# A change to a kernel

A Trainium2 kernel in raw Bass. Each change is traced through the code before it is run; then its result is given, and at the end why.

## The inputs

From the reference program:

~~~python
kernel_name = 'mk_gnn_resnorm_d2_gnn_r8_48f0ff'
~~~

The reference program's inputs, by name, type and shape:

~~~text
x: float32 [6250, 128]
src: int32 [206250]
dst: int32 [206250]
edge_attr_64: float32 [206250, 64]
L0_gnn_W_pre: float32 [320, 128]
L0_gnn_b_pre: float32 [128]
L0_gnn_W_post1: float32 [1664, 128]
L0_gnn_b_post1: float32 [128]
L0_gnn_W_post2: float32 [128, 128]
L0_gnn_b_post2: float32 [128]
L1_gnn_gcn_w: float32 [128, 128]
L1_gnn_gcn_b: float32 [128]
L1_gnn_gat_w: float32 [128, 256]
L1_gnn_att_src: float32 [2, 128]
L1_gnn_att_dst: float32 [2, 128]
L1_gnn_gat_b: float32 [128]
L1_gnn_ln_gamma: float32 [128]
L1_gnn_ln_beta: float32 [128]
~~~

## The kernel

This version passes the check below. Parts that the changes do not touch are left out, as marked.

~~~python
from contextlib import ExitStack
import concourse.bass as bass
from concourse import mybir
F32 = mybir.dt.float32
BF16 = mybir.dt.bfloat16
F16 = mybir.dt.float16
I32 = mybir.dt.int32
ALU = mybir.AluOpType
ACT = mybir.ActivationFunctionType
ds = bass.ds
N = 6250
E = 206250
NP = 6400
NB = NP // 128
CH = 512
# ... lines 16 to 19 left out
W = 32
# ... lines 21 to 41 left out
class Entry:
    def __init__(self, i, o):
        self.i, self.o = i, o
    def at(self, n=0):
        return self.i + (self.o + n)
    def slot(self, m):
        return self.o % m
    def uses(self, m, n=0):
        return (self.i + (self.o + m * (1 + n))) // m
# ... lines 51 to 67 left out
        self.eng, self.sem, self.n = eng, sem, 0
# ... lines 69 to 76 left out
def build(nc, d, out, upto=99):
    with ExitStack() as top:
        def sem(name):
            return top.enter_context(nc.semaphore(name))
        def sbt(stack, name, shape, dt=F32):
            return stack.enter_context(nc.sbuf_tensor(name, shape, dt))
# ... lines 83 to 98 left out
        TAB = dram("TAB", [NP, 130])
        ADT = dram("ADT", [NP, 2])
# ... lines 101 to 108 left out
        ones = sbt(top, "ones", [128, 128])
# ... lines 110 to 112 left out
        s_sync = sem("s_sync")
        s_pad = sem("s_pad")
        l_gw = sem("l_gw")
        with ExitStack() as ph:
# ... lines 117 to 180 left out
            def _(e):
# ... lines 182 to 185 left out
                e.memset(ones[:, :], 1.0).then_inc(p_c, 1)
# ... lines 187 to 211 left out
            def _(e):
                e.wait_ge(p_in, 48)
                e.wait_ge(p_c, 3)
                for b in range(NB):
# ... lines 216 to 222 left out
                    e.matmul(t[:, 128:256], ones[:, :], bpre[:, :], start=False, stop=True).then_inc(p_mm, 1)
                    if b == 0:
                        e.wait_ge(p_rw, 1)
                        for k in range(2):
                            n = (NPR, NCH)[k]
                            e.matmul(pb[k][:, 0:n], ones[0:1, :], rows[0:1, k, 0:n],
                                     start=True, stop=True).then_inc(p_bc, 1)
            @blk.scalar
            def _(e):
# ... lines 232 to 242 left out
                for b in range(NB):
# ... lines 244 to 247 left out
                    e.copy(stg[:, g % 2, b % 5, :], pw[b % 4][:, 0:256]).then_inc(p_ev, 1)
# ... lines 249 to 263 left out
            def _(e):
# ... lines 265 to 310 left out
                for j in range(TJ):
# ... lines 312 to 314 left out
                    ch(e.tensor_reduce(cols[:, 0:1], tmp[:, 0, 0:NPR], mybir.AxisListType.X, ALU.add))
# ... lines 316 to 320 left out
                    for k in range(2):
                        ch(e.tensor_tensor(tmp[:, 1, 0:NPR], tmp[:, 0, 0:NPR], ob[:, k, 0:NPR], ALU.mult))
                        ch.sync()
                        ch(e.tensor_reduce(cols[:, 1 + k:2 + k], tmp[:, 1, 0:NPR], mybir.AxisListType.X, ALU.add))
# ... lines 325 to 387 left out
def wait(e, s, v):
    if not isinstance(v, int) or v > 0:
        e.wait_ge(s, v)
# ... lines 391 to 395 left out
def wait_sync(e, s, v, pad):
    e.wait_ge(s, v)
    e.sem_inc(pad, 1)
def load_T(e, tb, k):
    return e.value_load(tb[0:1, TK + k:TK + k + 1], min_val=NCH - TLESS, max_val=TMAX - TLESS) + TLESS
def chunk_of(e, tb, j):
    return e.value_load(tb[0:1, ds(j.at(), 1)], min_val=0, max_val=NCH - 1)
def pair_of(e, tb, j):
    return e.value_load(tb[0:1, ds(j.at(), 1)], min_val=0, max_val=NCH - 2)
def wait_pair(e, s, j, n):
    if j.o % 2 == 0:
        e.wait_ge(s[j.slot(4) // 2], n * j.uses(4))
def base_of(e, tb, j):
    return e.value_load(tb[0:1, ds(j.at() + TMAX, 1)], min_val=0, max_val=N)
def phase_l0(nc, d, v):
    sbt, pst = v["sbt"], v["pst"]
    used = []
    def sem(name):
        used.append(nc.alloc_semaphore(name=name))
        return used[-1]
# ... lines 416 to 418 left out
    with ExitStack() as ph:
# ... lines 420 to 447 left out
        l_g = [v["sem"](f"l_g{k}") for k in range(4)]
# ... lines 449 to 453 left out
        s_a1 = sem("l_a1")
# ... lines 455 to 457 left out
        s_t1 = sem("l_t1")
# ... lines 459 to 469 left out
        s_sync = v["s_sync"]
# ... lines 471 to 473 left out
        def _(e):
# ... lines 475 to 478 left out
            def loads(j):
# ... lines 480 to 483 left out
                bases = base_of(e, tb, j), base_of(e, tb, o)
# ... lines 485 to 487 left out
                if not j.first(4):
                    wait_sync(e, l_g[k], 64 * j.uses(4, -1), s_sync)
                    wait_sync(e, l_g[k + 1], 64 * j.uses(4, -1), s_sync)
                e.dma_start(ms[:, two, :], d["meta"][ds(c, 2), :, 0:4].rearrange("a p s -> p a s")).then_inc(l_ms[r], 16)
                if not j.first(4):
                    wait_sync(e, s_p1, done, s_sync)
                e.dma_start(ZR[0:64, two, :].rearrange("p a n -> p (a n)"), d["eft"][:, ds(e0, 2 * CH)]).then_inc(l_in[r], 16)
                for h in range(2):
                    e.dma_start(WB[64:KW, k + h, :], Btab[ds(bases[h], W), :]).then_inc(l_in[r], 16)
                if not j.first(4):
                    wait_sync(e, s_zr, done, s_sync)
                e.dma_start(dstb[64:KW, two, :].rearrange("p a n -> p (a n)"),
                            DF[ds(e0, 2 * CH)].partition_broadcast(W)).then_inc(l_db[r], 16)
            def load_dst(j):
# ... lines 502 to 505 left out
                if not j.first(4):
                    wait_sync(e, s_oh, j.at(-2), s_sync)
                e.dma_start(md[:, k:k + 2, :], MD[ds(c, 2), :, 4:12].rearrange("a p s -> p a s")).then_inc(l_md[k // 2], 16)
# ... lines 509 to 523 left out
        def _(e):
# ... lines 525 to 530 left out
            def d1(j):
                k = j.slot(4)
                wait_pair(e, l_db, j, 16)
                e.tensor_scalar(ZR[64:KW, k, :], dstb[64:KW, k, :], baseF[64:KW, ds(j.at(), 1)], nid[64:KW, 0:1],
                                ALU.subtract, ALU.is_equal).then_inc(s_zr, 1)
            def d2(j):
                wait(e, s_p1, j.at(1))
                wait(e, l_g[j.slot(4)], 64 * j.uses(4))
                e.tensor_tensor(EE[:, j.slot(4), 1, :], Z[:, :],
                                G[:, j.slot(4), :, :].rearrange("p s f -> p (s f)"), ALU.add).then_inc(s_d2, 1)
            def hot(j):
# ... lines 542 to 545 left out
                e.scalar_tensor_tensor(oh[:, k, :, :], iotaW[:, 0:W].unsqueeze(1).to_broadcast([128, 8, W]),
                                       baseF[:, ds(j.at(), 1)],
                                       md[:, k, :].unsqueeze(2).to_broadcast([128, 8, W]),
                                       ALU.add, ALU.is_equal).then_inc(s_oh, 1)
            def d3(j):
# ... lines 551 to 555 left out
                e.tensor_tensor_scan(ST[:, q, 0, :], mm2[:, k // 2, 0, ds(k % 2 * CH, CH)], ET[q][:, :], ST[:, 1 - q, 0, CH - 1:CH],
                                     ALU.mult, ALU.max)
                e.tensor_tensor_scan(ST[:, q, 1, :], mm2[:, k // 2, 1, ds(k % 2 * CH, CH)], ET[q][:, :], ST[:, 1 - q, 1, CH - 1:CH],
# ... lines 559 to 562 left out
            def d4(j, S, n, lo, turn, s_out):
                b = kept(e, regs, j)
                wait(e, s_t1, turn)
                if not j.first(1):
                    wait(e, s_out, j.at())
                a = acc[:, lo:lo + n, ds(b, W)]
# ... lines 569 to 575 left out
        def _(e):
# ... lines 577 to 583 left out
            def half(j):
                k = j.slot(4)
                wait(e, s_oh, j.at(1))
                e.copy(ohb[:, k, :, :], oh[:, k, 0:4, :]).then_inc(s_a1, 1)
            def masks(j):
# ... lines 589 to 595 left out
                e.dma_start(mm2[:, r, :, :], MM[:, ds(c * CH, 2 * CH)].partition_broadcast(128)).then_inc(l_m[r], 16)
            def back(j, a):
                q = j.slot(2)
                wait(e, s_p3[a], j.at(1))
                e.copy(BS[:, q, a, :], BK[a][:, :]).then_inc(s_a2[a], 1)
# ... lines 601 to 604 left out
            def e1(j):
# ... lines 606 to 608 left out
                if not j.first(2):
                    wait(e, s_t1, j.at(-1))
                q = j.slot(2)
                p = slice(2 * q * W, (2 * q + 2) * W)
                e.copy(SN[p, q, :, :], SS[p, 0:256].rearrange("p (a n) -> p a n", a=2)).then_inc(s_e1, 1)
            def e2(j):
                wait(e, s_p4, j.at(1))
                wait(e, s_t1, j.at(1))
                q = j.slot(2)
                p = slice(2 * (1 - q) * W, 2 * (2 - q) * W)
                e.copy(SN[p, q, :, :], SX[p, 0:256].rearrange("p (a n) -> p a n", a=2)).then_inc(s_e2, 1)
            pipeline(e, T, U, D, [(5, e1), (2, a1), (2, masks), (3, half), (5, a2a), (5, a2b), (6, e2)])
        @blk.tensor
        def _(e):
# ... lines 623 to 659 left out
            def t1(j):
                turn(j)
                wait(e, s_a1, j.at(1))
                for s in range(4):
                    mm = e.matmul(TT[:, W * j.slot(2):W * j.slot(2) + W], onesb[:, :], ohb[:, j.slot(4), s, :], start=(s == 0), stop=(s == 3))
                mm.then_inc(s_t1, 1)
            def t2(j):
                if j.o >= -2:
# ... lines 668 to 670 left out
                    halves(j).then_inc(s_t1, 1)
# ... lines 672 to 692 left out
def steps(n, stages, before=None):
# ... lines 694 to 707 left out
def phase_n1(nc, d, v):
    sbt, pst = v["sbt"], v["pst"]
    used = []
    def sem(name):
        used.append(nc.alloc_semaphore(name=name))
        return used[-1]
    acc, ident, ones, dinv = v["acc"], v["ident"], v["ones"], v["dinv"]
# ... lines 715 to 717 left out
    with ExitStack() as ph:
# ... lines 719 to 814 left out
        def _(e):
# ... lines 816 to 834 left out
            ch(e.tensor_reduce(c2[:, 0:1], nt[:, 0, :], mybir.AxisListType.X, ALU.add))
            ch(e.tensor_tensor_scan(inc[:, :], ones[0:NB, :], nt[:, 0, :], 0.0, ALU.mult, ALU.add))
# ... lines 837 to 920 left out
        def _(e):
# ... lines 922 to 932 left out
            def h(g):
# ... lines 934 to 936 left out
                e.activation(hh[:, q, 0:n], hh[:, q, 0:n], ACT.Relu, bias=b1[:, 0:1])
# ... lines 938 to 940 left out
                e.activation(xb[:, q, 0:n], xt[:, g % 3, 0:n], ACT.Identity, bias=b2[:, 0:1], scale=2.0).then_inc(s_h, 1)
# ... lines 942 to 945 left out
            def k(g):
                c, n, _ = cols(g)
                e.wait_ge(s_s, g + 1)
                e.copy(acc[:, 1, c], XT[:, 0:n]).then_inc(s_k, 1)
# ... lines 950 to 1002 left out
def phase_sum(nc, d, v):
    sbt, pst = v["sbt"], v["pst"]
    used = []
    def sem(name):
        used.append(nc.alloc_semaphore(name=name))
        return used[-1]
    acc, ident, iotaW = v["acc"], v["ident"], v["iotaW"]
    XS, RPD, VL, WTD, tb, baseF = v["XS"], v["RPD"], v["VL"], v["WTD"], v["tb"], v["baseF"]
    s_sync, s_pool = v["s_sync"], v["s_pool"]
    with ExitStack() as ph:
# ... lines 1013 to 1031 left out
        S = [pst(ph, f"Sc{k}", [128, 512]) for k in range(2)]
# ... lines 1033 to 1035 left out
        before = rest[:, NB * DB:NB * DB + 4 * NR * RUN]
# ... lines 1037 to 1039 left out
        l_mt = [sem(f"c_mt{k}") for k in range(4)]
        l_g = [v["sem"](f"c_g{k}") for k in range(4)]
        l_r = v["sem"]("c_r")
# ... lines 1043 to 1073 left out
        def last_entries(e, X, f):
            with e.bass.Fori(JN, X, 4, engines=bass.OrderedEngineSet([e.engine])) as i:
# ... lines 1076 to 1080 left out
        def _(e):
# ... lines 1082 to 1091 left out
            def load(x):
                k = x.slot(4)
                c = e.value_load(tb[0:1, ds(nth(e, j0, x), 1)], min_val=0, max_val=NCH - 1)
                if not x.first(4):
                    wait_sync(e, l_g[k], 64 * x.uses(4, -1), s_sync)
                    wait_sync(e, s_oh, x.at(-3), s_sync)
                e.dma_start(meta[:, k, :], d["meta"][ds(c, 1), :, :].rearrange("a p s -> (a p) s")).then_inc(l_mt[k], 16)
# ... lines 1099 to 1108 left out
        def _(e):
# ... lines 1110 to 1115 left out
            def gather(x):
                k = x.slot(4)
                wait(e, l_mt[k], 16 * x.uses(4))
# ... lines 1119 to 1125 left out
            X = entries(e)
# ... lines 1127 to 1134 left out
            with e.bass.Fori(4, X, 4, engines=bass.OrderedEngineSet([e.engine])) as i:
# ... lines 1136 to 1138 left out
        def _(e):
# ... lines 1140 to 1151 left out
            ch(e.tensor_reduce(jf[:, 0:1], rc[0:1, 0, :], mybir.AxisListType.X, ALU.min))
# ... lines 1153 to 1161 left out
            ch(e.tensor_reduce(jf[:, 2:3], cf[:, :], mybir.AxisListType.X, ALU.add))
# ... lines 1163 to 1186 left out
            j0, X = entry0(e), entries(e)
            e.sem_inc(s_ot, 2)
            def pair(k, t, w):
                e.tensor_scalar(O1[:, k, t, :], iotaD[:, 0:128], VA[:, 1, t, ds(w, 1)], None, ALU.is_equal)
                return e.tensor_scalar(O2[:, k, t, :], iotaD[:, :], VA[:, 0, t, ds(w, 1)], None, ALU.is_equal)
            def total(at, k, n, added):
                wait(e, s_ap, n)
                wait(e, s_ad, added)
                a = acc[:, 1, ds(at, DB)]
                e.tensor_tensor(a, a, OT[k][:, 0:DB], ALU.add).then_inc(s_ot, 1)
            def onehot(x):
                k = x.slot(4)
                wait(e, l_mt[k], 16 * x.uses(4))
                if not x.first(4):
                    wait(e, s_mm, x.at(-3))
                e.scalar_tensor_tensor(oh[:, k, :, :], iotaW[:, 0:W].unsqueeze(1).to_broadcast([128, 4, W]),
                                       baseF[:, ds(nth(e, j0, x), 1)],
                                       meta[:, k, 4:8].unsqueeze(2).to_broadcast([128, 4, W]),
                                       ALU.add, ALU.is_equal).then_inc(s_oh, 1)
            def add(x):
                b = e.value_load(tb[0:1, ds(nth(e, j0, x) + TMAX, 1)], min_val=0, max_val=N)
# ... lines 1208 to 1210 left out
                a = acc[:, 1, ds(b, W)]
# ... lines 1212 to 1238 left out
            last_entries(e, X, entry)
            for o in range(3):
                add(Entry(X, o - 3))
            total((ND - 1) * DB, (ND - 1) % 2, ND + 2, X)
        @blk.scalar
        def _(e):
            e.sem_inc(s_ev, 2)
            for g in range(NR):
                e.wait_ge(s_vt, g + 1)
                for c in range(2):
                    e.copy(VA[:, c, :, g * 128:(g + 1) * 128],
                           TV[g % 2][:, c * 256:(c + 1) * 256].rearrange("p (t w) -> p t w", t=2)).then_inc(s_va, 1)
            def block(w0, k0, b, es):
                if b:
                    wait(e, s_ap, w0 // DW + 1)
                for j in range(DW):
                    w, q = w0 + j, (k0 + j) % 2
                    wait(e, s_pm, w + 1)
                    e.copy(C[b % 2][:, :, j * WD:(j + 1) * WD],
# ... lines 1258 to 1260 left out
        def _(e):
            e.sem_inc(s_ap, 2)
            e.wait_ge(s_jt, 1)
            X = entries(e)
# ... lines 1265 to 1270 left out
            def gathered(x):
                k, q = x.slot(4), x.slot(2)
                wait(e, s_oh, x.at(1))
                wait(e, l_g[k], 64 * x.uses(4))
# ... lines 1275 to 1313 left out
            last_entries(e, X, entry)
            for o in range(2):
                gathered(Entry(X, o - 2))
    recycle(nc, used)
def phase_gcn(nc, d, v):
    sem, sbt, pst = v["sem"], v["sbt"], v["pst"]
    acc, ident, ones, dinv = v["acc"], v["ident"], v["ones"], v["dinv"]
    TAB, ADT = v["TAB"], v["ADT"]
    NG = len(GROUPS)
    with ExitStack() as ph:
        gw, gwT, at, gb, w = v["gw"], v["gwT"], v["at"], v["gb"], v["l_gw"]
# ... lines 1325 to 1422 left out
                ch.raises(s_f1)
            def f2(g):
                c, n, nb = cols(g)
                q = g % 2
                e.wait_ge(s_rs, g + 1)
                ch(e.reciprocal(rs[:, q, 0:nb], rs[:, q, 0:nb]))
                ch.sync()
                for b in range(nb):
                    ch(e.scalar_tensor_tensor(tt[:, q, b, :], tt[:, q, b, :], mv[:, q, b, 0:1], gb[:, 1, :],
                                              ALU.subtract, ALU.mult))
                ch.sync()
                if g >= 2:
                    e.wait_ge(s_h, g - 1)
                for b in range(nb):
                    ch(e.scalar_tensor_tensor(zz[:, q, b, :], tt[:, q, b, :], rs[:, q, b:b + 1], gb[:, 2, :],
                                              ALU.mult, ALU.add))
                ch.raises(s_f2)
            def gg(g):
                c, n, nb = cols(g)
                q = g % 2
                e.wait_ge(s_ab, g + 1)
                AV = AB[:, 0:4 * nb].rearrange("p (b k) -> p b k", k=4)
                q = g % 4
                if g >= 4:
                    e.wait_ge(s_o[q], 32 * (g // 4))
                ch(e.tensor_copy(ts[:, q, 0:nb, 128:130], AV[:, :, 0:2]))
                ch(e.tensor_copy(adt[:, q, 0:nb, :], AV[:, :, 2:4]))
                e.wait_ge(s_lr, g + 1)
                for h in range(2):
                    ch(e.tensor_tensor(acc[0:1, 3 + h, c], lr[0:1, h, 0:n], LR[h][0:1, 0:n], ALU.max))
                ch.raises(s_g)
            def first(g):
                f1(g)
                if g == 0:
                    e.wait_ge(s_pv, 1)
                    ch(e.tensor_copy(vv[:, 0:2, :].rearrange("p k h -> p (k h)"), PV[:, :]))
                    ch.sync()
                    ch(e.tensor_tensor(vv[:, 2, :], vv[:, 0, :], vv[:, 1, :], ALU.add))
                    ch.raises(s_vv)
            steps(NG, [(1, f2), (0, first), (3, gg)])
        @blk.scalar
        def _(e):
            def r(g):
                nb = cols(g)[2]
                e.wait_ge(s_f1, g + 1)
                e.activation(rs[:, g % 2, 0:nb], rs[:, g % 2, 0:nb], ACT.Sqrt).then_inc(s_rs, 1)
            def h(g):
                nb, q = cols(g)[2], g % 2
                e.wait_ge(s_f2, g + 1)
                if g >= 4:
                    e.wait_ge(s_o[g % 4], 32 * (g // 4))
                    e.wait_ge(s_t, g - 3)
                e.activation(ts[:, g % 4, 0:nb, 0:128], zz[:, q, 0:nb, :], ACT.Silu).then_inc(s_h, 1)
            def c1(g):
                c, n, nb = cols(g)
                e.wait_ge(s_t, g + 1)
                for h in range(2):
                    i = e.copy(acc[:, 1 + h, c], HT[:, 0:n])
                i.then_inc(s_c1, 1)
            def scaled(g):
                _, n, _ = cols(g)
                e.wait_ge(s_ab, g + 1)
                if g >= 1:
                    e.wait_ge(s_g, g)
                for h in range(2):
                    i = e.mul(lr[0:1, h, 0:n], LR[h][0:1, 0:n], 0.2)
                i.then_inc(s_lr, 1)
            def store(g):
                c, n, nb = cols(g)
                q = g % 4
                e.wait_ge(s_g, g + 1)
                e.dma_start(TAB[c, :].rearrange("(b p) f -> p b f", p=128), ts[:, q, 0:nb, :]).then_inc(s_o[q], 16)
                e.dma_start(ADT[c, :].rearrange("(b p) f -> p b f", p=128), adt[:, q, 0:nb, :]).then_inc(s_o[q], 16)
            steps(NG, [(4, store), (2, c1), (1, h), (0, r), (3, scaled)])
            for k in range(4):
                e.wait_ge(s_o[k], 32 * len(range(k, NG, 4)))
def phase_gat(nc, d, v):
    sem, sbt, pst = v["sem"], v["sbt"], v["pst"]
    acc, baseF, tb, iotaW = v["acc"], v["baseF"], v["tb"], v["iotaW"]
    ident, ones, TAB, ADT = v["ident"], v["ones"], v["TAB"], v["ADT"]
# ... lines 1503 to 1512 stand in the diff
        EX = sbt(ph, "EX", [128, 2, 256])
        P = sbt(ph, "P", [128, 2, 256])
        lt = sbt(ph, "lt", [128, 2, 3])
        ln = sbt(ph, "ln", [1, 2, 2, 2 * W])
        df = sbt(ph, "df", [1, 2, 2 * W])
        sc = sbt(ph, "sc", [1, 4, 2 * W])
        nl = sbt(ph, "nl", [128, 2, 1])
        dsum = sbt(ph, "dsum", [128, 4, 1])
        neg = sbt(ph, "neg", [1, 1])
        zw = sbt(ph, "zw", [128, 128], BF16)
        zm = sbt(ph, "zm", [128, CH], BF16)
        MT = [pst(ph, f"MT{k}", [128, CH]) for k in range(2)]
        LT = pst(ph, "LT", [128, 512])
        NL = pst(ph, "NL", [128, 512])
        PT = [pst(ph, f"PT{k}", [128, CH]) for k in range(2)]
        SR = [pst(ph, f"SR{k}", [128, 512]) for k in range(2)]
        l_mt = [sem(f"g_mt{k}") for k in range(4)]
        l_g = [sem(f"g_g{k}") for k in range(8)]
        s_iob = sem("g_iob")
        s_nq = sem("g_nq")
        s_m = sem("g_m")
        s_t1 = sem("g_t1")
        s_mx = sem("g_mx")
        s_lt0 = sem("g_lt0")
        s_lt = sem("g_lt")
        s_a1 = sem("g_a1")
        s_t2 = sem("g_t2")
        s_ln = sem("g_ln")
        s_l1 = sem("g_l1")
        s_df = sem("g_df")
        s_st = sem("g_st")
        s_lk = sem("g_lk")
        s_sc = sem("g_sc")
        s_t3 = sem("g_t3")
        s_nl = sem("g_nl")
        s_ex = sem("g_ex")
        s_t4 = sem("g_t4")
        s_p = sem("g_p")
        s_t5 = sem("g_t5")
        s_u1 = sem("g_u1")
        s_u = sem("g_u")
        s_i = sem("g_i")
        s_pool = v["s_pool"]
        s_sync = v["s_sync"]
        blk = ph.enter_context(nc.Block())
        U, D = 8, 8
        @blk.sync
        def _(e):
            T = load_T(e, tb, 1)
            def load(j):
                if j.o % 2:
                    return
                k = j.slot(8)
# ... lines 1566 to 1576 stand in the diff
            T = load_T(e, tb, 1)
            def gather(j):
                k = j.slot(8)
                if j.o % 2 == 0:
                    wait(e, l_mt[k // 2], 48 * j.uses(8))
                if not j.first(8):
                    wait(e, s_t5, j.at(-7))
                e.sem_inc(s_pool, 1)
                for s in range(4):
                    e.indirect_dma_start(G[:, k, s, :], None, TAB,
                                         bass.IndirectOffsetOnAxis(ap=meta[:, k, s:s + 1], axis=0)).then_inc(l_g[k], 16)
            pipeline(e, T, U, D, [(0, gather)])
        @blk.vector
        def _(e):
            e.memset(zw[:, :], 0.0).then_inc(s_i, 1)
            e.memset(zm[:, :], 0.0).then_inc(s_i, 1)
            e.memset(neg[:, :], -1.0).then_inc(s_i, 1)
            e.tensor_tensor(i2[:, :], ident[:, 0:2 * W], ident[:, 2 * W:4 * W], ALU.add).then_inc(s_i, 1)
            T = load_T(e, tb, 1)
            base = {}
            regs = [e.alloc_register(f"g_base{k}") for k in range(8)]
            L = lambda b: acc[0:1, 3:5, ds(b, W)]
            UD = lambda b: ((slice(0, 128), acc[:, 1:3, ds(b, W)], 0), (slice(32, 33), acc[32:33, 3:5, ds(b, W)], 4 * W))
            sr = lambda j, p, o: SR[j.slot(2)][p, o:o + 2 * W].rearrange("p (n h) -> p h n", h=2)
            def window(j):
                q = j.slot(2)
                e.tensor_scalar(iob[:, q, :], iotaW[:, 0:W], baseF[:, ds(j.at(), 1)], None, ALU.add).then_inc(s_iob, 1)
            def outside(j):
                k, q = j.slot(8), j.slot(2)
                if j.o % 2 == 0:
                    wait(e, l_mt[k // 2], 48 * j.uses(8))
                wait(e, s_iob, j.at(1))
                e.tensor_tensor(neq[:, q, :, :], iob[:, q:q + 1, :].to_broadcast([128, 4, W]),
                                meta[:, k, 4:8].unsqueeze(2).to_broadcast([128, 4, W]),
                                ALU.not_equal).then_inc(s_nq, 1)
            def masked(j):
                k, q = j.slot(8), j.slot(2)
                wait(e, l_g[k], 64 * j.uses(8))
                wait(e, s_nq, j.at(1))
                for h in range(2):
                    i = e.scalar_tensor_tensor(M[:, q, :, :, h], neq[:, q, :, :], -BIG,
                                               G[:, k, :, 128 + h:129 + h].to_broadcast([128, 4, W]),
                                               ALU.mult, ALU.add)
                i.then_inc(s_m, 1)
# ... lines 1621 to 1631 stand in the diff
                e.scalar_tensor_tensor(lt[:, q, 2:3], lt[:, q, 1:2], 0.2, lt[:, q, 1:2], ALU.mult, ALU.max).then_inc(s_lt, 1)
            def new_max(j):
                q = j.slot(2)
                base[0] = keep(e, regs, j, base_of(e, tb, j))
                wait(e, s_t2, j.at(1))
                if not j.first(1):
                    wait(e, s_st, j.at())
                e.tensor_tensor(lr[:, q, :].rearrange("p (n h) -> p h n", h=2), L(base[0]),
                                LT[0:1, 0:2 * W].rearrange("p (n h) -> p h n", h=2), ALU.max).then_inc(s_l1, 1)
                wait(e, s_l1, j.at(1))
                e.tensor_tensor(ln[:, q, :, :], lr[:, q, :].unsqueeze(1).to_broadcast([1, 2, 2 * W]),
                                LT[0:1, 2 * W:4 * W].unsqueeze(1).to_broadcast([1, 2, 2 * W]), ALU.max).then_inc(s_ln, 1)
            def step_max(j):
                q = j.slot(2)
                wait(e, s_ln, j.at(1))
                e.tensor_tensor(df[:, q, :].rearrange("p (n h) -> p h n", h=2), L(base[0]),
                                ln[:, q, 0, :].rearrange("p (n h) -> p h n", h=2), ALU.subtract).then_inc(s_df, 1)
            def leak(j):
                q = j.slot(2)
                wait(e, s_a1, j.at(1))
                e.scalar_tensor_tensor(TE[:, q, :], TE[:, q, :], 0.2, TE[:, q, :], ALU.mult, ALU.max).then_inc(s_lk, 1)
            def rescale(j):
                base[1] = kept(e, regs, j)
                wait(e, s_t5, j.at(1))
                if not j.first(1):
                    wait(e, s_u, j.at())
                for p, a, o in UD(base[1]):
                    i = e.tensor_tensor(a, a, sr(j, p, 2 * W), ALU.mult)
                i.then_inc(s_u1, 1)
            def add(j):
                wait(e, s_u1, j.at(1))
                for p, a, o in UD(base[1]):
                    i = e.tensor_tensor(a, a, sr(j, p, o), ALU.add)
                i.then_inc(s_u, 1)
            pipeline(e, T, U, D, [(1, window), (7, rescale), (1, outside), (7, add), (1, masked), (2, highest),
                                  (3, leak), (2, score), (2, leak_score), (3, new_max), (3, step_max)])
        @blk.scalar
        def _(e):
            T = load_T(e, tb, 1)
            def a1(j):
                k, q = j.slot(8), j.slot(2)
# ... lines 1673 to 1679 stand in the diff
            def keep_max(j):
                b = base_of(e, tb, j)
                e.copy(acc[0:1, 3:5, ds(b, W)], ln[:, j.slot(2), 0, :].rearrange("p (n h) -> p h n", h=2)).then_inc(s_st, 1)
            def a3(j):
                q = j.slot(2)
                wait(e, s_t3, j.at(1))
                e.copy(nl[:, q, :], NL[:, 0:1]).then_inc(s_nl, 1)
                wait(e, s_lk, j.at(1))
                wait(e, s_nl, j.at(1))
                e.activation(EX[:, q, :], TE[:, q, :], ACT.Exp, bias=nl[:, q, 0:1],
                             accum_out=dsum[:, j.slot(4), :]).then_inc(s_ex, 1)
            def a4(j):
                q = j.slot(2)
                wait(e, s_t4, j.at(1))
                e.copy(P[:, q, :], PT[q][:, 0:256]).then_inc(s_p, 1)
            pipeline(e, T, U, D, [(5, a4), (4, a3), (2, a1), (3, a2), (3, keep_max)])
        @blk.tensor
        def _(e):
            e.wait_ge(s_i, 4)
            T = load_T(e, tb, 1)
            def warm(bank, n):
# ... lines 1701 to 1707 stand in the diff
                warm(MT[q], 2)
# ... lines 1709 to 1714 stand in the diff
                e.transpose(LT[0:1, 0:4 * W], lt[:, j.slot(2), 2:3], ident[:, :]).then_inc(s_t2, 1)
            def t3(j):
                wait(e, s_ln, j.at(1))
                e.matmul(NL[:, 0:1], ln[:, j.slot(2), :, :].rearrange("p s n -> p (s n)"), neg[:, :],
                         start=True, stop=True).then_inc(s_t3, 1)
            def t4(j):
                q = j.slot(2)
                wait(e, s_ex, j.at(1))
                warm(PT[q], 2)
                for s in range(2):
                    m = e.transpose(PT[q][:, s * 128:(s + 1) * 128], EX[:, q, s * 128:(s + 1) * 128], ident[:, :])
                m.then_inc(s_t4, 1)
            def t5(j):
                k, q = j.slot(8), j.slot(2)
                wait(e, s_p, j.at(1))
                if not j.first(2):
                    wait(e, s_u, j.at(-1))
                warm(SR[q], 2)
                e.matmul(SR[q][:, 2 * W:4 * W], ones[0:1, :], sc[:, j.slot(4), :], start=True, stop=True)
                e.matmul(SR[q][0:64, 4 * W:6 * W], dsum[:, j.slot(4), :].to_broadcast([128, 64]), i2[:, :],
                         start=True, stop=True)
                for s in range(4):
                    m = e.matmul(SR[q][:, 0:2 * W], G[:, k, s, 0:128], P[:, q, s * 2 * W:(s + 1) * 2 * W],
                                 start=(s == 0), stop=(s == 3))
                m.then_inc(s_t5, 1)
            pipeline(e, T, U, D, [(6, t5), (4, t4), (1, t1), (3, t3), (2, t2)])
def phase_n3(nc, d, v, out):
    sem, sbt, pst = v["sem"], v["sbt"], v["pst"]
    acc, ident, X1D = v["acc"], v["ident"], v["X1D"]
    NG, NB, R = len(GROUPS), NP // 128, 3
    with ExitStack() as ph:
        gw = sbt(ph, "gw3", [128, 256])
        gb = sbt(ph, "gb3", [128, 3, 128])
        x1 = sbt(ph, "x13", [128, R, 4, 128])
        tt = sbt(ph, "tt3", [128, R, 4, 128])
        tu = sbt(ph, "tu3", [128, R, 4, 128])
        zz = sbt(ph, "zz3", [128, R, 4, 128])
        yy = sbt(ph, "yy3", [128, R, 4, 128])
        oo = sbt(ph, "oo3", [128, R, 4, 128])
        dt = sbt(ph, "dt3", [2 * NB, 128])
        rd = sbt(ph, "rd", [128, 2 * NB])
        bn = sbt(ph, "bn3", [128, 4, 6])
        mv = sbt(ph, "mv3", [128, 2, R, 4, 2])
        rs = sbt(ph, "rs3", [128, 2, R, 4])
        nm = sbt(ph, "nm3", [128, R, 4])
        H = [[pst(ph, f"H{h}{k}", [128, 512]) for k in range(2)] for h in range(2)]
        DN = pst(ph, "DN", [128, 512])
        w = sem("o_w")
        s_den = sem("o_dn")
        s_td = sem("o_td")
        s_rd = sem("o_rd")
        s_x = [sem(f"o_x{k}") for k in range(R)]
        s_o = [sem(f"o_o{k}") for k in range(R)]
        s_mm = sem("o_mm")
        s_t = sem("o_t")
        s_a = sem("o_a")
        s_p = sem("o_p")
        s_f = [sem("o_f0"), sem("o_f1")]
        s_rs = [sem("o_r0"), sem("o_r1")]
        s_z = sem("o_z")
        s_h = sem("o_h")
        s_y = sem("o_y")
        s_n = sem("o_n")
        s_out = sem("o_out")
        s_v = sem("o_v")
        blk = ph.enter_context(nc.Block())
        def cols(g):
            o, n = GROUPS[g]
            return slice(o, o + n), n, n // 128
        def scale(g, h, b):
            col = h * NB + GROUPS[g][0] // 128 + b
            return rd[:, col:col + 1]
        @blk.sync
        def _(e):
            for h in range(2):
                e.dma_start(dt[h * NB:(h + 1) * NB, :], acc[32:33, 3 + h, :].rearrange("o (b p) -> o b p", p=128)).then_inc(s_den, 16)
            e.dma_start(gw[:, :], d["gatw"]).then_inc(w, 16)
            for k, t in enumerate(("gatb", "gamma", "beta")):
                e.dma_start(gb[:, k, :], d[t].partition_broadcast(128)).then_inc(w, 16)
            def load(g):
# ... lines 1795 to 1901 left out
        def _(e):
            e.wait_ge(s_rd, 1)
            def head1(g):
# ... lines 1905 to 1908 left out
                for b in range(nb):
                    m = e.activation(tu[:, q, b, :], H[1][g % 2][:, b * 128:(b + 1) * 128], ACT.Identity, scale=scale(g, 1, b))
# ... lines 1911 to 1921 left out
            def last(g):
# ... lines 1923 to 1926 left out
                for b in range(nb):
                    m = e.activation(oo[:, q, b, :], yy[:, q, b, :], ACT.Identity, bias=nm[:, q, b:b + 1],
# ... lines 1929 to 1978 left out
~~~

## The check

Each version is built for the chip and then run in the instruction-level simulator with its race detector on. The run must end, and the outputs must be finite and agree with the reference within bounds. A version can fail by a data race, a semaphore race, a deadlock, NaN or inf, wrong values, a read of memory that it has not written, or a refusal by the build. The simulator fills memory that was never written with NaN and refuses most reads of bytes that still belong to an earlier tile. The race detector takes semaphore waits and drains, with what follows from them, as order. Queue order serves between TensorE's matmuls and transposes, except in the row-tile case below; on another engine it does not order a compute instruction's write after an earlier compute instruction's read, whatever the distance. It also counts as data races, when nothing orders them, two engines on one PSUM bank and 32-partition quadrant, reads included; two matmuls from different row tiles of one tiling mode into one bank and quadrant; and two Pool instructions in which different Q7 cores both read or both write the same 16 partitions, the cores being counted from each operand's start partition. A wait on an engine's compute instruction covers its earlier compute instructions. Most reads of SBUF or PSUM bytes last written under another tensor's name are refused, padding included.

## Change 1, to the kernel above

~~~diff
--- before.py
+++ after.py
@@ -1503,10 +1503,11 @@
     with ExitStack() as ph:
         meta = sbt(ph, "metat", [128, 8, 12], I32)
         G = sbt(ph, "Gt", [128, 8, 4, 130])
-        ad = sbt(ph, "ad", [128, 8, 1])
+        ad = sbt(ph, "ad", [1, 8, 2, 2 * W])
         iob = sbt(ph, "iobt", [128, 2, W])
         neq = sbt(ph, "neqt", [128, 2, 4, W])
         M = sbt(ph, "M", [128, 2, 4, W, 2])
+        adc = sbt(ph, "adc", [128, 2, 1])
         i2 = sbt(ph, "i2", [128, 2 * W])
         lr = sbt(ph, "lrt", [1, 2, 2 * W])
         TE = sbt(ph, "TE", [128, 2, 256])
@@ -1566,11 +1567,10 @@
                 c = pair_of(e, tb, j)
                 bases = base_of(e, tb, j), base_of(e, tb, Entry(j.i, j.o + 1))
                 if not j.first(8):
-                    wait_sync(e, s_a1, j.at(-6), s_sync)
-                    wait_sync(e, s_lt0, j.at(-6), s_sync)
+                    wait_sync(e, s_t1, j.at(-6), s_sync)
                 e.dma_start(meta[:, k:k + 2, :], d["meta"][ds(c, 2), :, :].rearrange("a p s -> p a s")).then_inc(l_mt[k // 2], 16)
                 for h in range(2):
-                    e.dma_start(ad[:, k + h, :], ADT[ds(bases[h], W), :].rearrange("(a n) h -> a (n h)", a=1).to_broadcast([2, 2 * W])).then_inc(l_mt[k // 2], 16)
+                    e.dma_start(ad[:, k + h, :, :], ADT[ds(bases[h], W), :].rearrange("(a n) h -> a (n h)", a=1).unsqueeze(1).to_broadcast([1, 2, 2 * W])).then_inc(l_mt[k // 2], 16)
             pipeline(e, T, U, D, [(0, load)])
         @blk.gpsimd
         def _(e):
@@ -1621,11 +1621,12 @@
             def highest(j):
                 q = j.slot(2)
                 wait(e, s_t1, j.at(1))
-                e.tensor_reduce(lt[:, q, 0:1], MT[q][:, 0:256], mybir.AxisListType.X, ALU.max).then_inc(s_mx, 1)
+                e.tensor_reduce(lt[:, q, 0:1], MT[q][:, 0:256], mybir.AxisListType.X, ALU.max)
+                e.tensor_copy(adc[:, q, :], MT[q][:, 256:257]).then_inc(s_mx, 1)
             def score(j):
                 k, q = j.slot(8), j.slot(2)
                 wait(e, s_mx, j.at(1))
-                e.tensor_tensor(lt[:, q, 1:2], lt[:, q, 0:1], ad[:, k, :], ALU.add).then_inc(s_lt0, 1)
+                e.tensor_tensor(lt[:, q, 1:2], lt[:, q, 0:1], adc[:, q, :], ALU.add).then_inc(s_lt0, 1)
             def leak_score(j):
                 q = j.slot(2)
                 wait(e, s_lt0, j.at(1))
@@ -1673,7 +1674,7 @@
                 wait(e, s_mx, j.at(1))
                 if not j.first(2):
                     wait(e, s_ex, j.at(-1))
-                e.activation(TE[:, q, :], MT[q][:, 0:256], ACT.Identity, bias=ad[:, k, 0:1]).then_inc(s_a1, 1)
+                e.activation(TE[:, q, :], MT[q][:, 0:256], ACT.Identity, bias=adc[:, q, 0:1]).then_inc(s_a1, 1)
             def a2(j):
                 wait(e, s_df, j.at(1))
                 e.activation(sc[:, j.slot(4), :], df[:, j.slot(2), :], ACT.Exp).then_inc(s_sc, 1)
@@ -1701,7 +1702,7 @@
                 for _ in range(n):
                     e.matmul(bank[:, :], zw[:, :], zm[:, :], start=True, stop=True)
             def t1(j):
-                q = j.slot(2)
+                k, q = j.slot(8), j.slot(2)
                 wait(e, s_m, j.at(1))
                 if not j.first(2):
                     wait(e, s_a1, j.at(-1))
@@ -1709,6 +1710,10 @@
                 for s in range(2):
                     m = e.transpose(MT[q][:, s * 128:(s + 1) * 128],
                                     M[:, q, 2 * s:2 * s + 2, :, :].rearrange("p s n h -> p (s n h)"), ident[:, :])
+                if j.o % 2 == 0:
+                    wait(e, l_mt[k // 2], 48 * j.uses(8))
+                m = e.matmul(MT[q][:, 256:257], ad[:, k, :, :].rearrange("a t n -> a (t n)"), ones[0:1, 0:1],
+                             start=True, stop=True)
                 m.then_inc(s_t1, 1)
             def t2(j):
                 wait(e, s_lt, j.at(1))
~~~

### Trace

1. Hunks in order.
 - Allocation: `ad` goes from `[128, 8, 1]` to `[1, 8, 2, 2 * W]`, and `adc` `[128, 2, 1]` is new.
 - Sync `load`: the waits on `s_a1` and `s_lt0` give way to one on `s_t1`. The `ad` DMA targets one partition and still raises `l_mt[k // 2]`.
 - `highest`: the reduce loses its increment. A `tensor_copy` from `MT[q][:, 256:257]` to `adc` raises `s_mx`.
 - `score` and `a1` read `adc[:, q]` instead of `ad[:, k]`.
 - `t1`: `k` is computed, `l_mt` is waited on for even `j.o`, and a matmul of `ad` by `ones[0:1, 0:1]` into `MT[q][:, 256:257]` carries `s_t1`.

2. Space and shapes. `ad` grows from 32 B to 8*2*64*4 = 4096 B per partition, and `adc` adds 8 B. The total cannot be formed, because the top-level tensors are left out; this growth is small. For the DMA, `ADT[ds(base, 32), :]` is [32, 2], becomes [1, 64], then [1, 1, 64], and broadcasts to [1, 2, 64]. The destination `ad[:, k + h, :, :]` is [1, 2, 64]. Only the source repeats, which the Trainium skill's DMA page allows. The last rows reach at most 6250 + 32 = 6282, below 6400.

3. Is the column the same as the old one? Formerly partition t*64 + (n*2 + h) got ADT[base + n, h]. Now the row `a (t n)` has that value at index t*64 + n*2 + h, and `lhsT.T @ 1.0` puts it at that output partition. The transposed `M` has rows `(s n h)` with two s of 64 each, so the values match.

4. Is the new matmul legal? The stationary operand is [1, 128] fp32 at partition 0, the moving one is [1, 1] fp32 at partition 0, and the output is [128, 1] fp32 in PSUM. `t3` has exactly this form, with `ln[:, ...]` flattened to [1, 128] against `neg` [1, 1] into `NL[:, 0:1]`. `ones` is set to 1.0 by `e.memset(ones[:, :], 1.0)` in the first phase under the same name. `MT[q]` is 512 fp32 wide, so column 256 lies in its bank.

5. Does `start=True` hurt the transposed columns 0 to 255? The Trainium skill's PSUM page says that such a matmul clears bits over the bank and quadrants, not data. Nothing accumulates into those columns afterwards; the next writers are `warm` and the transposes two entries later. The values remain for `highest` and `a1`.

6. Are there row tile troubles? The transposes and `warm` contract over 128 rows, while the new matmul contracts over 1. These are not two row tiles of one tiling mode. `warm(MT[q], 2)` writes column 256 before the matmul does. The TensorE page says that matmuls start and complete in program order, so the one `s_t1` on the last matmul also stands for both transposes.

7. `load` reuse of slots. First trips, j = 0, 2, 4, 6: `first(8)` skips the wait. At j = 8, slots 0 and 1 are rewritten; `s_t1 >= 2` means that t1(0) and t1(1) are done. At j = 22, slots 6 and 7 wait for 16, thus t1(14) and t1(15). The PE is the only reader of `ad`, and its read in t1 is the instruction that increments, so the overwrite is ordered.

8. What else did the removed waits protect? `meta` is read by the indirect gathers and by `outside`. t1(j-7) waits on `s_m`; `masked` before it waits on `l_g[k]` at 64 per use, all four gathers, and on `s_nq`, which `outside` raises. So `s_t1` carries both readers. The old ACT and DVE readers of `ad` no longer exist. The `G` slots keep their own wait on `s_t5`.

9. Can the `l_mt` waits be met by different increments? Each pair adds 16 + 2*16 = 48. For j = 0, the Pool, DVE and PE wait for 48; j = 8 raises to 96 only after t1(1), which follows the PE wait for j = 0 in queue. The Pool and DVE waits precede l_g, s_nq, s_m and then t1. For odd j the even wait has run earlier on the PE, and the pair's DMAs all count on that same semaphore. The race does not arise.

10. Could the new wait deadlock? t1(8) needs load(8), which needs t1(1). `s_m` for entry 8 already implies the load, since `outside` waits on the same 48 per use. There is no cycle, on the last trip either, where no load follows.

11. `adc` write after read. `highest(j)` overwrites the slot read by score(j-2) on DVE and a1(j-2) on ACT.
 - ACT: t1(j) waits `s_a1` at j-1, so a1(j-2) is done, and `highest(j)` waits for t1(j).
 - DVE: queue order would not serve. However, `leak_score(j-2)` waits on `s_lt0` at j-1, and it precedes `highest(j)` on DVE, since both are stage 2. For j = 2, that is `s_lt0 >= 1`, covering score(0).

12. Read after write: `score` and `a1` both wait on `s_mx`, now raised by the copy. A wait on it covers the earlier reduce writing `lt[:, q, 0:1]` too. Each entry still raises `s_mx` once, so counts hold.

13. PSUM bank of `MT[q]`: DVE reads after `s_t1`, ACT reads after `s_mx`, and the PE writes again only after `s_a1` for j-2. a1(j-2) itself followed the DVE copy. No two engines meet in the bank. The copy takes one PSUM input on VectorE, which is allowed.

14. The riskiest access is the reuse of `adc[:, q, :]`, closed by the `s_lt0` wait in `leak_score` and by `wait(e, s_a1, j.at(-1))` in `t1`. The slot reuse of `ad` is closed by `s_t1` on the matmul. No fault was found in the printed lines, so the version is expected to pass; the residual doubt lies in the unseen space total.

Verdict before the run: it passes the check (chance of passing: 88 in 100).

### Result

The version passed the check. It also gave the right result on a Trainium2 chip.

## Why change 1 passed

A near version failed with a data race:

~~~text
PsumBankConflict: PSUM bank conflict (core 0): Activation READ(MT0) and the earlier DVE READ(MT0) both use PSUM bank 0, partitions 0-31, and nothing orders them: the earlier instruction is DVE instruction #6936 and engine Activation is only synchronized with DVE instructions through #6935.
Prior Instruction I-11172 : DVE TensorTensor wait:S[g_mx]>=1 out=[dt.float32@lt_set+1:[[6, 128], [1, 1]]] in=[dt.float32@lt_set:[[6, 128], [1, 1]], dt.float32@MT0_set+256:[[512, 128], [1, 1]]] op=AluOpType.add  update:S[g_lt0]++1
Current Instruction I-12331 : ACT TensorCopy wait:S[g_mx]>=1 out=[dt.float32@adc_set:[[2, 128], [1, 1]]] in=[dt.float32@MT0_set+256:[[512, 128], [1, 1]]]  update:S[g_ac]++1
~~~

From that version to this one:

~~~diff
--- before.py
+++ after.py
@@ -1534,5 +1534,4 @@
         s_m = sem("g_m")
         s_t1 = sem("g_t1")
-        s_ac = sem("g_ac")
         s_mx = sem("g_mx")
         s_lt0 = sem("g_lt0")
@@ -1623,9 +1622,10 @@
                 q = j.slot(2)
                 wait(e, s_t1, j.at(1))
-                e.tensor_reduce(lt[:, q, 0:1], MT[q][:, 0:256], mybir.AxisListType.X, ALU.max).then_inc(s_mx, 1)
+                e.tensor_reduce(lt[:, q, 0:1], MT[q][:, 0:256], mybir.AxisListType.X, ALU.max)
+                e.tensor_copy(adc[:, q, :], MT[q][:, 256:257]).then_inc(s_mx, 1)
             def score(j):
                 k, q = j.slot(8), j.slot(2)
                 wait(e, s_mx, j.at(1))
-                e.tensor_tensor(lt[:, q, 1:2], lt[:, q, 0:1], MT[q][:, 256:257], ALU.add).then_inc(s_lt0, 1)
+                e.tensor_tensor(lt[:, q, 1:2], lt[:, q, 0:1], adc[:, q, :], ALU.add).then_inc(s_lt0, 1)
             def leak_score(j):
                 q = j.slot(2)
@@ -1675,6 +1675,4 @@
                 if not j.first(2):
                     wait(e, s_ex, j.at(-1))
-                e.copy(adc[:, q, :], MT[q][:, 256:257]).then_inc(s_ac, 1)
-                wait(e, s_ac, j.at(1))
                 e.activation(TE[:, q, :], MT[q][:, 0:256], ACT.Identity, bias=adc[:, q, 0:1]).then_inc(s_a1, 1)
             def a2(j):
~~~

The weakest place was `MT[q]`, now with one more column read from PSUM. `a1` waits `s_mx` at `j.at(1)`, the only wait in it that orders ACT after this entry's DVE work on the bank. In this version the last DVE read of the bank, `e.tensor_copy(adc[:, q, :], MT[q][:, 256:257]).then_inc(s_mx, 1)`, carries that increment. `score` then reads `adc`, which is SBUF. The wait covers the earlier reduce too, so ACT meets no DVE reader in the bank. PE rewrites it only after `s_a1`.

The near version raised `s_mx` on the reduce and let `score` read `MT[q][:, 256:257]` afterwards. The message names the pair: DVE `TensorTensor` #6936 reading `MT0_set+256`, and ACT `TensorCopy` of the same column, with ACT synchronized only through #6935. Both wait for `S[g_mx]>=1`, and neither waits for the other.

Two reads suffice. The deciding rule is in the check and the message, and the Trainium skill's PSUM page agrees: ScalarE and VectorE reads of one bank and quadrant collide on the chip, in 20 of 20 executes. The chip run of this version gave the right result; no chip run of the near version is shown.

The trace in hindsight. The forecast was right. Step 13 decided it: ACT reads `MT[q]` after `s_mx`, and the DVE copy that raises it is the last DVE reader. Step 12 adds that the same wait covers the reduce. Recounted: `ad` 8*2*64*4 = 4096 bytes; `s_t1` at j = 8 is 2, at j = 22 is 16; each pair adds 48 to `l_mt`; for j = 2 `s_lt0` is 1. The last step ranked the reuse of `adc` as riskiest, while the near version broke in the bank that step 13 closed. The space total in step 2 rested on left-out lines; the successful build settles it.

To carry over. When a second value is put in a PSUM bank that two engines read, check that the wait admitting the second engine covers the first engine's last access to that bank, reads included.
